# A change to a kernel

A Trainium2 kernel in raw Bass. Each change is traced through the code before it is run; then its result is given, and at the end why.

## The inputs

From the reference program:

~~~python
kernel_name = 'mk_gps_d1_gnn_r8_bff6d9'
~~~

The reference program's inputs, by name, type and shape:

~~~text
x: float32 [384, 1024]
src: int32 [12288]
dst: int32 [12288]
edge_type_5: int32 [12288]
L0_gnn_edge_type_weights: float32 [4]
L0_gnn_wq: float32 [1024, 1024]
L0_gnn_bq: float32 [1024]
L0_gnn_wk: float32 [1024, 1024]
L0_gnn_bk: float32 [1024]
L0_gnn_wv: float32 [1024, 1024]
L0_gnn_bv: float32 [1024]
L0_gnn_wiq: float32 [1024, 1024]
L0_gnn_biq: float32 [1024]
L0_gnn_wik: float32 [1024, 1024]
L0_gnn_bik: float32 [1024]
L0_gnn_wiv: float32 [1024, 1024]
L0_gnn_biv: float32 [1024]
L0_gnn_wo: float32 [1024, 1024]
L0_gnn_bo: float32 [1024]
L0_mix_Wq: float32 [1024, 1024]
L0_mix_bq: float32 [1024]
L0_mix_Wk: float32 [1024, 1024]
L0_mix_bk: float32 [1024]
L0_mix_Wv: float32 [1024, 1024]
L0_mix_bv: float32 [1024]
L0_mix_Wo: float32 [1024, 1024]
L0_mix_bo: float32 [1024]
L0_ffn_base_W: float32 [1024, 1024]
L0_ffn_base_b: float32 [1024]
L0_ffn_disc_mu: float32 [8, 1024]
L0_ffn_disc_sigma: float32 [8, 1024]
L0_ffn_down_W: float32 [8, 1024, 64]
L0_ffn_down_b: float32 [8, 64]
L0_ffn_up_W: float32 [8, 64, 1024]
L0_ffn_up_b: float32 [8, 1024]
L0_ffn_conv_W: float32 [8, 1024, 1024]
L0_ffn_conv_b: float32 [8, 1024]
~~~

## The kernel

This version passes the check below. Parts that the changes do not touch are left out, as marked.

~~~python
from contextlib import ExitStack
import concourse.bass as bass
from concourse import mybir
F32 = mybir.dt.float32
F32R = mybir.dt.float32r
BF16 = mybir.dt.bfloat16
F16 = mybir.dt.float16
I32 = mybir.dt.int32
U32 = mybir.dt.uint32
ALU = mybir.AluOpType
ACT = mybir.ActivationFunctionType
X = mybir.AxisListType.X
ds = bass.ds
P = 128
N = 384
D = 1024
NT = N // P
KB = D // P
HD = 64
HALF = 512
E = 12288
CH = E // P
GCH = CH // 2
CJ = 3
EXPERTS = 8
R = 64
EPS = 1e-5
SCALE = 1.0 / HD ** 0.5
ABSENT = -1e30
SLOTS = 3
A_BASE = [4 * m for m in range(6)]
B_BASE = [24, 24, 0]
TAIL = [(b % 3, (32, 32, 8)[b % 3] + b // 3) for b in range(32)]
E_AT = [16, 17, 18, 19, 20, 21, 22, 26]
V_AT = [23, 24, 25, 27, 28, 29, 30, 31]
DVE_SPLITS = (25, 28, 30, 31)
C_USES, E_USES, V_USES = TAIL[:16], [TAIL[i] for i in E_AT], [TAIL[i] for i in V_AT]
SCORE_BANKS = ((2, 3, 4), (5, 6, 2))
TURN_BANKS = (5, 6, 4)
C_BANKS = ((3, 4, 5), (0, 1, 2))
E_BANKS = ((4, 5, 3), (0, 1, 2))
LN_BANKS = (6, 0, 2)
C_ID, C_IOTA, C_TRI, C_POW, C_ONES, C_EIDX, C_ONE, C_ALL = 0, 128, 512, 640, 736, 864, 872, 1000
def gps_layer(nc, x, out, weights, conv, down, upT, up_b, down_b, conv_b, disc, bias_cols,
              rows, edge_weights, edge_rows, edge_cols, consts):
    with ExitStack() as ctx:
        def sb(name, shape, dt):
            return ctx.enter_context(nc.sbuf_tensor(name, shape, dt))
        def sem(name):
            return ctx.enter_context(nc.semaphore(name))
        key_dram = nc.dram_tensor("key_dram", [CH, P], F32, kind="Internal").ap()
        raw = [sb(f"raw{s}", [P, D], F32) for s in range(SLOTS)]
        w_hi = [sb(f"w_hi{s}", [P, D], F32R) for s in range(SLOTS)]
        w_lo = [sb(f"w_lo{s}", [P, D], F32R) for s in range(SLOTS)]
        xT = [sb(f"xT_{c}", [P, KB, N], F32R) for c in ("hi", "lo")]
        T0 = [sb(f"T0_{c}", [P, KB, N], F32R) for c in ("hi", "lo")]
# ... lines 57 to 61 left out
        U = sb("U", [P, 6 * D], F32)
# ... lines 63 to 115 left out
        PS = ctx.enter_context(nc.psum_tensor("PS", [P, 8, HALF], F32))
# ... lines 117 to 138 left out
        w_in = [sem(f"w_in{s}") for s in range(SLOTS)]
        hi_ready = [sem(f"hi_ready{s}") for s in range(SLOTS)]
        lo_ready = [sem(f"lo_ready{s}") for s in range(SLOTS)]
        w_used = [sem(f"w_used{s}") for s in range(SLOTS)]
        keys_zeroed = sem("keys_zeroed")
# ... lines 144 to 176 left out
        k_flipped = sem("k_flipped")
# ... lines 178 to 197 left out
        feat_hi = sem("feat_hi")
        feat_ready = sem("feat_ready")
        coeff_done = sem("coeff_done")
        mixv_ready = sem("mixv_ready")
# ... lines 202 to 216 left out
        loss_step = sem("loss_step")
        loss_sum = sem("loss_sum")
        idx_ready = sem("idx_ready")
        small_in = sem("small_in")
        convb_in = sem("convb_in")
        down_hi = sem("down_hi")
        down_ready = sem("down_ready")
        aug_hi = sem("aug_hi")
        aug_ready = sem("aug_ready")
        aug_zero = sem("aug_zero")
        hdown_done = sem("hdown_done")
        hlow_ready = sem("hlow_ready")
        h_step = sem("h_step")
        hT_hi = sem("hT_hi")
        hT_ready = sem("hT_ready")
        pc_hi = sem("pc_hi")
        pc_ready = sem("pc_ready")
        y_done = sem("y_done")
        y_ready = sem("y_ready")
        stored = sem("stored")
        block = ctx.enter_context(nc.Block())
        @block.sync
        def _(sp):
            def load_weights(slot, use, src):
                sp.wait_ge(lo_ready[slot], use + 1)
                sp.dma_start(raw[slot][:], src).then_inc(w_in[slot], 16)
            for t in range(NT):
                sp.dma_start(x_rows[:, t, :], x[t * P:(t + 1) * P, :]).then_inc(x_in[t], 16)
            for m in range(6):
                with sp.Fori(0, KB // 2) as i:
                    for s in range(2):
                        load_weights(s, A_BASE[m] + i, weights[ds(i * 2 + (8 * m + s), 1)]
                                     .rearrange("a p n -> (a p) n"))
                    if m < 4:
                        for s in range(2):
                            sp.wait_ge(key_out, 16)
                            sp.wait_ge(xt_done, NT)
                            sp.wait_ge(live_ready, i * 2 + (8 * m + s + 1))
                            sp.dma_start(key_row[:, s, :],
                                         key_dram[ds(i * 2 * CJ + CJ * (8 * m + s), CJ), :]
                                         .rearrange("c e -> (c e)").partition_broadcast(P)
                                         ).then_inc(key_in[s], 16)
            with sp.Fori(0, KB) as j:
                load_weights(0, B_BASE[0] + j, weights[ds(j + 48, 1)].rearrange("a p n -> (a p) n"))
                sp.wait_ge(v_turned, j + 1)
                for s in range(2):
                    sp.wait_ge(bank_free[s], 1 + 24)
                sp.dma_start(v_cur, V2[:, ds(j, 1), :].rearrange("p a n -> p (a n)")).then_inc(v_in, 16)
                for t in (1, 2):
                    load_weights(t, B_BASE[t] + j, weights[ds(j + (48 + 8 * t), 1)]
                                 .rearrange("a p n -> (a p) n"))
            for b, (s, use) in enumerate(C_USES + E_USES[:7]):
                load_weights(s, use, weights[72 + b])
            sp.wait_ge(idx_ready, 1)
            expert = sp.value_load(pick_i[0:1, 0:1], min_val=0, max_val=EXPERTS - 1)
            sp.dma_start(raw_down, down[ds(expert, 1)].rearrange("a p k r -> (a p) k r")).then_inc(small_in, 16)
            sp.dma_start(raw_up, upT[ds(expert, 1)].rearrange("a p k r -> (a p) k r")).then_inc(small_in, 16)
            sp.dma_start(raw_upb, up_b[ds(expert, 1)].rearrange("a p k -> (a p) k")).then_inc(small_in, 16)
            sp.dma_start(raw_downb[0:R, :], down_b[ds(expert, 1)].rearrange("a r o -> (a r) o")).then_inc(small_in, 16)
            for b, (s, use) in enumerate(V_USES):
                if b == 3:
                    sp.dma_start(conv_row, conv_b[ds(expert, 1)].rearrange("a d -> (a d)").partition_broadcast(P)
                                 ).then_inc(convb_in, 16)
                    load_weights(*E_USES[7], weights[72 + 23])
                load_weights(s, use, conv[ds(expert * 8 + b, 1)].rearrange("a p n -> (a p) n"))
            for half in range(2):
                c = slice(half * HALF, (half + 1) * HALF)
                for t in range(NT):
                    sp.wait_ge(y_ready, half * NT + t + 1)
                    sp.dma_start(out[t * P:(t + 1) * P, c], x_rows[:, t, c]).then_inc(stored, 16)
            sp.wait_ge(stored, 16 * 2 * NT)
        @block.gpsimd
        def _(pool):
            def split_lo(slot, use):
                pool.wait_ge(hi_ready[slot], use + 1)
                pool.tensor_tensor(w_lo[slot][:], raw[slot][:], w_hi[slot][:].bitcast(F32),
                                   ALU.subtract).then_inc(lo_ready[slot], 1)
            given = [(lo_ready[s], 1) for s in range(SLOTS)] + [(w_used[s], 1) for s in range(SLOTS)] + [
                (live_ready, 2), (bank_free[0], 1), (bank_free[1], 1), (hot_used, 2), (v_turned, 1), (score_read, 1),
                (mixv_ready, 1), (mix_ready, 1), (o_summed, 1)]
            for n, (s, k) in enumerate(given):
                pool.memset(tiny[:, n:n + 1], 0.0).then_inc(s, k)
            split_lo(0, 0)
            pool.wait_ge(key_calc, 1)
            pool.dma_start(key_dram, erow[:, 0:P]).then_inc(key_out, 16)
            for m in range(6):
                with pool.Fori(0, KB // 2) as i:
                    split_lo(1, A_BASE[m] + i)
                    split_lo(0, A_BASE[m] + i + 1)
            def flip_k(j):
                pool.wait_ge(lo_ready[0], B_BASE[0] + j + 2)
                for h in range(2):
                    pool.tensor_copy(k_hi2[h][64 * (1 - h):64 * (2 - h), :],
                                     K2[64 * h:64 * h + 64, ds(j, 1), :].rearrange("p a n -> p (a n)")
                                     ).then_inc(k_flipped, 1)
                    pool.wait_ge(k_flipped, j * 2 + (h + 1))
            def pair(j, last):
                split_lo(1, B_BASE[1] + j)
                split_lo(2, B_BASE[2] + j)
                pool.wait_ge(feat_hi, j + 1)
                pool.tensor_tensor(feat[1][:], sq_q, feat[0][:].bitcast(F32),
                                   ALU.subtract).then_inc(feat_ready, 1)
                split_lo(0, B_BASE[0] + j + 1)
                if not last:
                    pool.wait_ge(score_done, j * 6 + 6)
                    flip_k(j + 1)
            for s in range(2):
                pool.wait_ge(bank_free[s], 1 + 24)
            flip_k(0)
            with pool.Fori(0, KB - 1) as j:
                pair(j, False)
            pair(KB - 1, True)
            pool.wait_ge(ql_ready, 2 * KB)
            pool.dma_start(row_bo, rows.partition_broadcast(P)).then_inc(rows_in, 16)
            pool.wait_ge(ol_ready, KB)
            pool.wait_ge(ml_ready, KB)
            pool.dma_start(x_rows, x.rearrange("(t p) d -> p t d", p=P)).then_inc(xr_in, 16)
            for b in range(1, 32):
                if b not in DVE_SPLITS:
                    split_lo(*TAIL[b])
        @block.scalar
        def _(act):
            def split_hi(slot, use):
                act.wait_ge(w_in[slot], use * 16 + 16)
                act.wait_ge(w_used[slot], use + 1)
                act.activation(w_hi[slot][:], raw[slot][:], ACT.Copy).then_inc(hi_ready[slot], 1)
            def guess_rstd(n):
                t = n % NT
                act.wait_ge(var_ready, n + 1)
                act.activation(rstd[:, 1, t:t + 1], rstd[:, 0, t:t + 1], ACT.Sqrt).then_inc(rstd_guess, 1)
            def norm_rows(which, done):
                guess_rstd(NT * which)
                if which:
                    split_hi(*E_USES[1])
                guess_rstd(NT * which + 1)
                act.wait_ge(rstd_ready, NT * which + 2)
                act.activation(xn_rows[:, 1, :], x_rows[:, 1, :], ACT.Identity, scale=rstd[:, 2, 1:2],
                               bias=rstd[:, 3, 1:2]).then_inc(done, 1)
                guess_rstd(NT * which + 2)
            def turned(t):
                b = LN_BANKS[t]
                return PS[:, b:b + 2, :].rearrange("p b (k n) -> p (b k) n", k=4), slice(t * P, (t + 1) * P)
            act.dma_start(cst[:], consts).then_inc(cst_in, 16)
            act.dma_start(ew[:], edge_weights.partition_broadcast(P)).then_inc(const_in, 16)
            act.dma_start(erow_i, edge_rows).then_inc(edges_in, 16)
            act.dma_start(ecol_i, edge_cols).then_inc(edges_in, 16)
            act.dma_start(bias[:], bias_cols).then_inc(const_in, 16)
            act.dma_start(disc_in[:], disc).then_inc(const_in, 16)
            norm_rows(0, xn_mid)
            split_hi(0, 0)
            for t in range(NT):
                act.wait_ge(xt_turned, t + 1)
                src, r = turned(t)
                act.activation(xT[0][:, :, r], src, ACT.Copy).then_inc(xt_hi, 1)
            def table_out(dst, done):
                for t in range(NT):
                    last = act.activation(dst[:, t, :], PS[:, 2 + t, 0:N], ACT.Copy)
                last.then_inc(done, 1)
            act.wait_ge(const_in, 48)
            for m in range(6):
                dst = [T0, T1, Q2, T0, K2, V2][m]
                with act.Fori(0, KB // 2) as i:
                    for s in range(2):
                        split_hi(1 - s, A_BASE[m] + i + s)
                        act.wait_ge(w_used[s], A_BASE[m] + i + 2)
                        plain = m in (2, 4, 5)
                        act.activation((dst if plain else dst[0])[:, ds(i * 2 + s, 1), :]
                                       .rearrange("p a n -> p (a n)"), PS[:, s, 0:N], ACT.Identity,
                                       bias=bias[:, ds(i * 2 + (8 * m + s), 1)]
                                       ).then_inc(bank_free[s] if plain else evac_hi, 1)
                if m == 0:
                    act.wait_ge(prep, 9)
                    act.activation(ew_t[:, 0:4], ew_t[:, 0:4], ACT.Exp).then_inc(aprep, 1)
                    act.wait_ge(aprep, 1)
                    act.activation(ew_t[:, 0:4], ew_t[:, 0:4], ACT.Ln, bias=1.0).then_inc(aprep, 1)
                    act.wait_ge(cst_in, 16)
                    act.activation(head_ones[:], cst[:, C_ONES:C_ONES + P], ACT.Copy).then_inc(aprep, 1)
                if m == 1:
                    act.wait_ge(table_done, 1)
                    table_out(mask, table1_read)
                if m == 3:
                    act.wait_ge(table_done, 2)
                    table_out(table2, table2_read)
            def split_qk(j):
                own = [slice(64 * h, 64 * h + 64) for h in range(2)]
                for dst, src in ((q_both, Q2), (k_hi2, K2)):
                    for h in range(2):
                        act.activation(dst[h][own[h], :],
                                       src[own[h], ds(j, 1), :].rearrange("p a n -> p (a n)"),
                                       ACT.Copy).then_inc(qk_hi, 1)
            def pair(j, last):
                split_hi(1, B_BASE[1] + j)
                act.wait_ge(w_used[0], B_BASE[0] + j + 2)
                act.activation(sq_q, PS[:, 0, 0:N], ACT.Square, bias=bias[:, ds(j + 6 * KB, 1)]).then_inc(sq_done, 1)
                act.wait_ge(v_turned, j + 2)
                act.activation(vs[:, :, :, 0:HD], PS[:, 7, 0:N].rearrange("p (t h d) -> p t h d", t=NT, h=2),
                               ACT.Copy).then_inc(vh_ready, 1)
                for h in range(2):
                    act.wait_ge(nmax_ready, j * 2 + (h + 1))
                    for t in range(NT):
                        act.activation(prob[:, h, t, :], prob[:, h, t, :], ACT.Exp, bias=nmax[:, h, t:t + 1],
                                       scale=SCALE, accum_out=ssum[:, h, t:t + 1]).then_inc(exp_done, 1)
                    if h == 0:
                        split_hi(2, B_BASE[2] + j)
                def turned_hi(h):
                    for t in range(NT):
                        act.wait_ge(prob_turned, j * 6 + (3 * h + t + 1))
                        if h:
                            act.wait_ge(pv_done, j * 2 + 1)
                        act.activation(probT[0][:, t, :], PS[:, TURN_BANKS[t], 0:N], ACT.Copy).then_inc(pT_hi, 1)
                def pv_copy(h):
                    act.wait_ge(pv_done, j * 2 + (h + 1))
                    rows_in_psum = slice(64 * (1 - h), 64 * (1 - h) + 64)
                    act.activation(pv_low[64 * h:64 * h + 64, :], PS[rows_in_psum, 7, 0:N],
                                   ACT.Copy).then_inc(pv_copied, 1)
                turned_hi(0)
                act.wait_ge(sq_summed, j + 1)
                act.activation(sq_q, sq_q, ACT.Exp, scale=-0.5).then_inc(feat_exp, 1)
                act.wait_ge(feat_exp, j + 1)
                act.activation(feat[0][:], sq_q, ACT.Copy).then_inc(feat_hi, 1)
                split_hi(0, B_BASE[0] + j + 1)
                pv_copy(0)
                turned_hi(1)
                if not last:
                    split_qk(j + 1)
                act.wait_ge(w_used[2], B_BASE[2] + j + 2)
                act.activation(mix_v, PS[:, 0, 0:N], ACT.Identity, bias=bias[:, ds(j + 8 * KB, 1)]).then_inc(mixv_ready, 1)
                act.wait_ge(mix_ready, j + 2)
                act.activation(T1[0][:, ds(j, 1), :].rearrange("p a n -> p (a n)"), mix_v, ACT.Copy).then_inc(mh_ready, 1)
                pv_copy(1)
                act.wait_ge(o_summed, j * 2 + 3)
                act.activation(T0[0][:, ds(j, 1), :].rearrange("p a n -> p (a n)"), attn_o, ACT.Copy).then_inc(oh_ready, 1)
# ... lines 449 to 478 left out
        def _(dve):
# ... lines 480 to 485 left out
            def step(ins):
                normed[0] += 1
                ins.then_inc(norm_step, 1)
                dve.wait_ge(norm_step, normed[0])
            def row_stats(which, t):
                for c in range(2):
                    dve.bn_stats(stats[:, t, c, :], x_rows[:, t, c * HALF:(c + 1) * HALF]).then_inc(norm_step, 1)
                normed[0] += 2
                dve.wait_ge(norm_step, normed[0])
                step(dve.bn_aggr(mv[:, t, :], stats[:, t, :, :].rearrange("p c s -> p (c s)")))
                dve.tensor_scalar(rstd[:, 0, t:t + 1], mv[:, t, 1:2], EPS, None, ALU.add).then_inc(var_ready, 1)
            def row_norm(which, t, done):
# ... lines 498 to 506 left out
                if t != 1:
                    dve.tensor_scalar(xn_rows[:, t, :], x_rows[:, t, :], mv[:, t, 0:1], z,
                                      ALU.subtract, ALU.mult).then_inc(done, 1)
            def turned(t):
                b = LN_BANKS[t]
                return PS[:, b:b + 2, :].rearrange("p b (k n) -> p (b k) n", k=4), slice(t * P, (t + 1) * P)
# ... lines 513 to 532 left out
            for t in range(NT):
                dve.wait_ge(xt_hi, t + 1)
                src, r = turned(t)
                dve.tensor_tensor(xT[1][:, :, r], src, xT[0][:, :, r].bitcast(F32),
                                  ALU.subtract).then_inc(xt_done, 1)
            dve.wait_ge(const_in, 48)
            dve.tensor_scalar(ew_t[:, 0:4], ew[:], -1.0, None, ALU.mult).then_inc(prep, 1)
            dve.wait_ge(prep, 7)
            dve.tensor_tensor(ew_t[:, 0:4], ew_t[:, 0:4], ew[:], ALU.min).then_inc(prep, 1)
            dve.tensor_scalar(ew_t[:, 4:8], ew[:], 0.0, None, ALU.max).then_inc(prep, 1)
            src_c, dst_c, type_c = (ecol[:, c * CH:(c + 1) * CH] for c in range(3))
            dve.scalar_tensor_tensor(out=ekey[:], in0=src_c, scalar=float(N), in1=dst_c,
                                     op0=ALU.mult, op1=ALU.add).then_inc(prep, 1)
            dve.tensor_scalar(digit[0], type_c, 1.0, 1.0, ALU.is_equal, ALU.mult).then_inc(prep, 1)
            dve.tensor_scalar(digit[1], type_c, 2.0, 2.0, ALU.is_equal, ALU.mult).then_inc(prep, 1)
            dve.tensor_scalar(digit[2], type_c, 3.0, 4.0, ALU.is_equal, ALU.mult).then_inc(prep, 1)
            dve.tensor_scalar(digit[3], type_c, 4.0, 8.0, ALU.is_ge, ALU.mult).then_inc(prep, 1)
            dve.tensor_scalar(digit[4], type_c, 0.0, 8.0, ALU.is_le, ALU.mult).then_inc(prep, 1)
            for c in range(1, 5):
                dve.wait_ge(prep, 14 + c)
                dve.tensor_tensor(digit[0], digit[0], digit[c], ALU.add).then_inc(prep, 1)
            dve.wait_ge(prep, 19)
            dve.tensor_tensor(digit[0], digit[0], cst[:, C_POW:C_POW + CH], ALU.mult).then_inc(prep, 1)
            mu, sg = disc_in[:, 0], disc_in[:, 1]
            dve.tensor_tensor(dterm[:, 3], sg, sg, ALU.mult).then_inc(prep, 1)
            dve.wait_ge(prep, 21)
            dve.reciprocal(dterm[:, 0], dterm[:, 3]).then_inc(prep, 1)
            dve.wait_ge(prep, 22)
            dve.tensor_tensor(dterm[:, 1], dterm[:, 0], mu, ALU.mult).then_inc(prep, 1)
            dve.wait_ge(prep, 23)
            dve.tensor_tensor(dterm[:, 2], dterm[:, 1], mu, ALU.mult).then_inc(prep, 1)
            dve.wait_ge(prep, 24)
            for m in range(4):
                dst = [T0, T1, None, T0][m]
                splits_before = [0, 8, 0, 16][m]
                with dve.Fori(0, KB // 2) as i:
                    for s in range(2):
                        job = i * 2 + (8 * m + s)
                        ch0 = i * 2 * CJ + CJ * (8 * m + s)
                        dve.wait_ge(key_in[s], i * 16 + (64 * m + 16))
                        for c in range(CJ):
                            if c:
                                dve.wait_ge(dup_ready, job * CJ + c)
                            dve.scalar_tensor_tensor(
                                out=key_junk, in0=key_row[:, s, c * P:(c + 1) * P], scalar=ekey[:, ds(ch0 + c, 1)],
                                in1=tri, op0=ALU.is_equal, op1=ALU.mult,
                                accum_out=dup[:, ds(ch0 + c, 1)]).then_inc(dup_ready, 1)
                        dve.wait_ge(dup_ready, job * CJ + CJ)
                        these = ds(ch0, CJ)
                        dve.scalar_tensor_tensor(out=live_w[:, these], in0=dup[:, these], scalar=0.0,
                                                 in1=etype[:, these], op0=ALU.is_equal,
                                                 op1=ALU.mult).then_inc(live_ready, 1)
                        dve.wait_ge(hot_used, job + 1)
                        for c in range(CJ):
                            dve.tensor_scalar(dst_hot[:, s, c, :], iota16[:], ecol[:, ds(ch0 + (c + CH), 1)], None,
                                              ALU.is_equal).then_inc(hot_ready, 1)
                        dve.wait_ge(live_ready, job + 3)
                        for c in range(CJ):
                            dve.tensor_scalar(src_hot[:, s, c, :], iota16[:], ecol[:, ds(ch0 + c, 1)],
                                              live_w[:, ds(ch0 + c, 1)], ALU.is_equal,
                                              ALU.mult).then_inc(hot_ready, 1)
                        if dst:
                            dve.wait_ge(evac_hi, i * 2 + (splits_before + s + 1))
                            j1 = ds(i * 2 + s, 1)
                            dve.scalar_tensor_tensor(
                                out=dst[1][:, j1, :].rearrange("p a n -> p (a n)"), in0=PS[:, s, 0:N],
                                scalar=bias[:, ds(job, 1)],
                                in1=dst[0][:, j1, :].rearrange("p a n -> p (a n)").bitcast(F32),
                                op0=ALU.add, op1=ALU.subtract).then_inc(bank_free[s], 1)
            dve.wait_ge(table2_read, 1)
            dve.wait_ge(table1_read, 1)
            dve.wait_ge(aprep, 2)
            dve.tensor_tensor(ew[:], ew_t[:, 0:4], ew_t[:, 4:8], ALU.add).then_inc(prep, 1)
            dve.wait_ge(prep, 25)
            dve.tensor_scalar(ew[:], ew[:], 1.0 / SCALE, None, ALU.mult).then_inc(prep, 1)
            dve.wait_ge(prep, 26)
            masks = [0]
            def masked(ins):
                masks[0] += 1
                ins.then_inc(mask_step, 1)
                dve.wait_ge(mask_step, masks[0])
            for t in range(NT):
                last = dve.copy_predicated(mask[:, t, :], PS[:, 2 + t, 0:N].bitcast(U32), table2[:, t, :])
            masked(last)
            masked(dve.tensor_scalar(codes.bitcast(I32), mask[:].bitcast(I32), 23, 3,
                                     ALU.logical_shift_right, ALU.bitwise_and))
            masked(dve.tensor_scalar(mask[:], mask[:], 0.0, ABSENT, ALU.is_equal, ALU.mult))
            for w in range(4):
                masked(dve.tensor_scalar(pick, codes.bitcast(I32), float(w), ew[:, w:w + 1],
                                         ALU.is_equal, ALU.mult))
                masked(dve.tensor_tensor(mask[:], mask[:], pick, ALU.add))
            def split_qk(j):
                own = [slice(64 * h, 64 * h + 64) for h in range(2)]
                for h in range(2):
                    dve.wait_ge(qk_hi, j * 4 + (h + 1))
                    dve.tensor_tensor(q_both[h][own[1 - h], :], Q2[own[h], ds(j, 1), :].rearrange("p a n -> p (a n)"),
                                      q_both[h][own[h], :].bitcast(F32), ALU.subtract).then_inc(ql_ready, 1)
                for h in range(2):
                    dve.wait_ge(qk_hi, j * 4 + (h + 3))
                    dve.tensor_tensor(k_lo0[h][own[h], :], K2[own[h], ds(j, 1), :].rearrange("p a n -> p (a n)"),
                                      k_hi2[h][own[h], :].bitcast(F32), ALU.subtract).then_inc(kl_ready, 1)
            def pair(j, last):
                def softmax_in(h):
                    for t in range(NT):
                        dve.wait_ge(score_done, j * 6 + (3 * h + t + 1))
                        dve.memset(tiny[:, 16 + 3 * h + t:17 + 3 * h + t], 0.0)
                        dve.tensor_tensor_reduce(prob[:, h, t, :], PS[:, SCORE_BANKS[h][t], 0:N], mask[:, t, :], 1.0,
                                                 3.0 * ABSENT, ALU.add, ALU.max,
                                                 smax[:, h, t:t + 1]).then_inc(score_read, 1)
                    dve.wait_ge(score_read, j * 6 + (3 * h + 4))
                    dve.tensor_scalar(nmax[:, h, :], smax[:, h, :], -SCALE, None, ALU.mult).then_inc(nmax_ready, 1)
                def normalise(h):
                    dve.wait_ge(exp_done, j * 6 + (3 * h + 3))
                    dve.reciprocal(rsum[:, h, :], ssum[:, h, :]).then_inc(recip_done, 1)
                    dve.wait_ge(recip_done, j * 2 + (h + 1))
                    for t in range(NT):
                        dve.tensor_scalar(prob[:, h, t, :], prob[:, h, t, :], rsum[:, h, t:t + 1], None,
                                          ALU.mult).then_inc(prob_ready, 1)
                def turned_lo(h):
                    for t in range(NT):
                        dve.wait_ge(pT_hi, j * 6 + (3 * h + t + 1))
                        dve.tensor_tensor(probT[1][:, t, :], PS[:, TURN_BANKS[t], 0:N],
                                          probT[0][:, t, :].bitcast(F32), ALU.subtract).then_inc(pT_ready, 1)
                def pv_sum(h):
                    r = slice(64 * h, 64 * h + 64)
                    dve.wait_ge(pv_copied, j * 2 + (h + 1))
                    dve.tensor_tensor(attn_o[r, :], PS[r, 7, 0:N], pv_low[r, :], ALU.add).then_inc(o_summed, 1)
                softmax_in(0)
                softmax_in(1)
                dve.wait_ge(vh_ready, j + 1)
                dve.tensor_tensor(vs[:, :, :, HD:P], PS[:, 7, 0:N].rearrange("p (t h d) -> p t h d", t=NT, h=2),
                                  vs[:, :, :, 0:HD].bitcast(F32), ALU.subtract).then_inc(vs_ready, 1)
                normalise(0)
                dve.wait_ge(w_used[1], B_BASE[1] + j + 2)
                dve.tensor_scalar(sq_k, PS[:, 1, 0:N], bias[:, ds(j + 7 * KB, 1)], None, ALU.add).then_inc(k_step, 1)
                dve.wait_ge(k_step, j * 2 + 1)
                dve.tensor_tensor(sq_k, sq_k, sq_k, ALU.mult).then_inc(k_step, 1)
                dve.wait_ge(k_step, j * 2 + 2)
                dve.wait_ge(sq_done, j + 1)
                dve.tensor_tensor(sq_q, sq_q, sq_k, ALU.add).then_inc(sq_summed, 1)
                turned_lo(0)
                normalise(1)
                pv_sum(0)
                turned_lo(1)
                if not last:
                    split_qk(j + 1)
                dve.wait_ge(coeff_done, j + 1)
                dve.wait_ge(mixv_ready, j + 2)
                dve.tensor_tensor(mix_v, PS[:, 2, 0:N], mix_v, ALU.mult).then_inc(mix_ready, 1)
                dve.wait_ge(mh_ready, j + 1)
                j1 = ds(j, 1)
                dve.tensor_tensor(T1[1][:, j1, :].rearrange("p a n -> p (a n)"), mix_v,
                                  T1[0][:, j1, :].rearrange("p a n -> p (a n)").bitcast(F32),
                                  ALU.subtract).then_inc(ml_ready, 1)
                pv_sum(1)
                dve.wait_ge(oh_ready, j + 1)
                dve.tensor_tensor(T0[1][:, j1, :].rearrange("p a n -> p (a n)"), attn_o,
                                  T0[0][:, j1, :].rearrange("p a n -> p (a n)").bitcast(F32),
                                  ALU.subtract).then_inc(ol_ready, 1)
            split_qk(0)
            with dve.Fori(0, KB - 1) as j:
                pair(j, False)
            pair(KB - 1, True)
            dve.wait_ge(rows_in, 16)
            dve.wait_ge(xr_in, 16)
            for r in range(2):
                if r:
                    dve.wait_ge(res_ready, NT)
                for t in range(NT):
                    dve.tensor_tensor(x_rows[:, t, :], x_rows[:, t, :], row_bo[:, r, :], ALU.add).then_inc(res_ready, 1)
            dve.wait_ge(res_ready, 2 * NT)
            def add_sums(half, t):
                c = slice(half * HALF, (half + 1) * HALF)
                if t < NT - 1:
                    dve.wait_ge(c_done, half * (NT - 1) + t + 1)
                else:
                    slot, use = C_USES[8 * half + 7]
                    dve.wait_ge(w_used[slot], use + 2)
                dve.tensor_tensor(x_rows[:, t, c], PS[:, C_BANKS[half][t], :], x_rows[:, t, c],
                                  ALU.add).then_inc(x2_ready, 1)
            for t in range(NT):
                add_sums(0, t)
            for t in range(2):
                add_sums(1, t)
                dve.wait_ge(x2_ready, NT + t + 1)
                row_stats(1, t)
                if t == 0:
                    row_norm(1, 0, x2n_ready)
            add_sums(1, 2)
            row_norm(1, 1, x2n_ready)
            dve.wait_ge(x2_ready, 2 * NT)
            row_stats(1, 2)
            row_norm(1, 2, x2n_ready)
            for t in range(NT):
                dve.wait_ge(x2_hi, t + 1)
                src, r = turned(t)
                dve.tensor_tensor(xT[1][:, :, r], src, xT[0][:, :, r].bitcast(F32),
                                  ALU.subtract).then_inc(x2_done, 1)
            dve.memset(t0l[:, 0:2 * D].bitcast(F32), 0.0).then_inc(aug_zero, 1)
            dve.memset(hT[0][R:P, :].bitcast(F32), 0.0)
            dve.memset(hT[1][R:P, :].bitcast(F32), 0.0).then_inc(aug_zero, 1)
            dve.wait_ge(aug_zero, 2)
            dve.memset(hT[0][R:R + 1, :].bitcast(F32), 1.0).then_inc(aug_zero, 1)
            dve.wait_ge(x2_copied, NT)
            dve.tensor_reduce(moments[:, 0, :], xn_T, X, ALU.add).then_inc(moment_done, 1)
            for k in range(KB):
                if k:
                    dve.wait_ge(moment_done, k + 1)
                dve.tensor_tensor_reduce(sq_junk, xn_T[:, k, :], xn_T[:, k, :], 1.0, 0.0, ALU.mult, ALU.add,
                                         moments[:, 1, k:k + 1]).then_inc(moment_done, 1)
            ls = [0]
            def lstep(ins):
                ls[0] += 1
                ins.then_inc(loss_step, 1)
                dve.wait_ge(loss_step, ls[0])
            dve.wait_ge(moment_done, KB + 1)
            lstep(dve.tensor_scalar(moments[:, 2, :], moments[:, 1, :], 1.0 / N, None, ALU.mult))
            lstep(dve.tensor_scalar(moments[:, 3, :], moments[:, 0, :], -2.0 / N, None, ALU.mult))
            m2 = moments[:, 2:3, :].broadcast_to([P, EXPERTS, KB])
            m1 = moments[:, 3:4, :].broadcast_to([P, EXPERTS, KB])
            lstep(dve.tensor_tensor(dterm[:, 3], dterm[:, 0], m2, ALU.mult))
            lstep(dve.tensor_tensor(dterm[:, 4], dterm[:, 1], m1, ALU.mult))
            lstep(dve.tensor_tensor(dterm[:, 3], dterm[:, 3], dterm[:, 4], ALU.add))
            lstep(dve.tensor_tensor(dterm[:, 3], dterm[:, 3], dterm[:, 2], ALU.add))
            lstep(dve.tensor_reduce(loss[:, 0, :], dterm[:, 3], X, ALU.add))
            dve.wait_ge(loss_sum, 1)
            lstep(dve.tensor_copy(loss[:, 1, :], PS[:, 7, 0:EXPERTS]))
            lstep(dve.tensor_reduce(loss[:, 2, 0:1], loss[:, 1, :], X, ALU.min))
            lstep(dve.tensor_scalar(loss[:, 3, :], loss[:, 1, :], loss[:, 2, 0:1], 100.0, ALU.is_gt, ALU.mult))
            lstep(dve.tensor_tensor(loss[:, 3, :], loss[:, 3, :], eidx, ALU.add))
            lstep(dve.tensor_reduce(loss[:, 4, 0:1], loss[:, 3, :], X, ALU.min))
            lstep(dve.tensor_scalar(loss[:, 4, 0:1], loss[:, 4, 0:1], float(EXPERTS - 1), None, ALU.min))
            dve.tensor_copy(pick_i[:], loss[:, 4, 0:1]).then_inc(idx_ready, 1)
            for t in range(NT):
# ... lines 767 to 771 left out
            dve.wait_ge(down_hi, 1)
            dve.tensor_tensor(wd[:, :, R:P], raw_down, wd[:, :, 0:R].bitcast(F32), ALU.subtract).then_inc(down_ready, 1)
            dve.wait_ge(aug_hi, 2)
            dve.tensor_tensor(aug[1][:, :, 0:R], raw_up, aug[0][:, :, 0:R].bitcast(F32), ALU.subtract).then_inc(aug_ready, 1)
            dve.tensor_tensor(aug[1][:, :, R:R + 1], raw_upb.unsqueeze(2), aug[0][:, :, R:R + 1].bitcast(F32),
                              ALU.subtract).then_inc(aug_ready, 1)
            def split_lo(b):
                s, use = TAIL[b]
                dve.wait_ge(hi_ready[s], use + 1)
                dve.tensor_tensor(w_lo[s][:], raw[s][:], w_hi[s][:].bitcast(F32),
                                  ALU.subtract).then_inc(lo_ready[s], 1)
            split_lo(25)
            dve.wait_ge(convb_in, 16)
            dve.wait_ge(res_ready, 3 * NT)
            for t in range(NT):
                dve.tensor_tensor(x_rows[:, t, :], x_rows[:, t, :], conv_row, ALU.add).then_inc(res_ready, 1)
            def split_p(half):
                c = slice(half * HALF, (half + 1) * HALF)
                dve.wait_ge(pc_hi, half + 1)
                dve.tensor_tensor(pc[1][:, c], PS[:, 6 + half, :], pc[0][:, c].bitcast(F32), ALU.subtract).then_inc(pc_ready, 1)
            split_lo(28)
            dve.wait_ge(hlow_ready, 1)
            dve.tensor_tensor(h_sum[0:R, :], PS[0:R, 7, 0:N], h_low[0:R, :], ALU.add).then_inc(h_step, 1)
            dve.wait_ge(h_step, 1)
            dve.tensor_scalar(h_sum[0:R, :], h_sum[0:R, :], raw_downb[0:R, :], 0.0, ALU.add, ALU.max).then_inc(h_step, 1)
            dve.wait_ge(hT_hi, 1)
            dve.tensor_tensor(hT[1][0:R, :], h_sum[0:R, :], hT[0][0:R, :].bitcast(F32), ALU.subtract).then_inc(hT_ready, 1)
            split_lo(30)
            split_p(0)
            split_lo(31)
            def final_rows(half):
                c = slice(half * HALF, (half + 1) * HALF)
                for t in range(NT):
                    dve.wait_ge(y_done, half * NT + t + 1)
                    dve.tensor_tensor(x_rows[:, t, c], PS[:, E_BANKS[half][t], :], x_rows[:, t, c],
                                      ALU.add).then_inc(y_ready, 1)
# ... lines 808 to 812 left out
        def _(pe):
            def turn(t, turned):
                for k in range(KB):
                    last = pe.transpose(PS[:, LN_BANKS[t] + k // 4, (k % 4) * P:(k % 4 + 1) * P],
                                        xn_rows[:, t, k * P:(k + 1) * P], ident)
                last.then_inc(turned, 1)
            def column_job(slot, use, src, bank, ks=range(KB)):
                o = PS[:, bank, 0:N]
                pe.wait_ge(hi_ready[slot], use + 1)
                for k in ks:
                    wh = w_hi[slot][:, k * P:(k + 1) * P]
                    pe.matmul(o, wh, src[0][:, k, :], start=(k == 0), stop=False)
                    pe.matmul(o, wh, src[1][:, k, :], start=False, stop=False)
                pe.wait_ge(lo_ready[slot], use + 2)
                for k in ks:
                    wl = w_lo[slot][:, k * P:(k + 1) * P]
                    last = pe.matmul(o, wl, src[0][:, k, :], start=False, stop=(k == KB - 1))
                if ks[-1] == KB - 1:
                    last.then_inc(w_used[slot], 1)
            def rows_of(bank, src, weights_in, part, slot, kp, k2, t, start, stop):
                return pe.matmul(bank, src[part][:, 2 * kp + k2, t * P:(t + 1) * P],
                                 weights_in[slot][:, k2 * HALF:(k2 + 1) * HALF], start=start, stop=stop)
            def row_block(slot, use, src, banks, kp, first):
                pe.wait_ge(hi_ready[slot], use + 1)
                for part in range(2):
                    for k2 in range(2):
                        for t in range(NT):
                            rows_of(banks[t], src, w_hi, part, slot, kp, k2, t,
                                    first and part == 0 and k2 == 0, False)
                pe.wait_ge(lo_ready[slot], use + 2)
                for k2 in range(2):
                    for t in range(NT):
                        last = rows_of(banks[t], src, w_lo, 0, slot, kp, k2, t, False, False)
                last.then_inc(w_used[slot], 1)
            def row_tile(bank, src, t, kp, slots, first, final):
                lasts = []
                for n, slot in enumerate(slots):
                    for k2 in range(2):
                        for part in range(2):
                            rows_of(bank, src, w_hi, part, slot, kp + n, k2, t,
                                    first and n == 0 and k2 == 0 and part == 0, False)
                    for k2 in range(2):
                        last = rows_of(bank, src, w_lo, 0, slot, kp + n, k2, t, False,
                                       final and n == 1 and k2 == 1)
                    lasts.append(last)
                return lasts
            def split_ready(slots_and_uses):
                for slot, use in slots_and_uses:
                    pe.wait_ge(hi_ready[slot], use + 1)
                    pe.wait_ge(lo_ready[slot], use + 2)
            pe.wait_ge(cst_in, 16)
            pe.wait_ge(xn_ready, 1)
# ... lines 865 to 902 left out
            with pe.Fori(0, KB) as j:
                pe.wait_ge(mixv_ready, j + 1)
                column_job(0, B_BASE[0] + j, xT, 0)
                pe.wait_ge(v_in, j * 16 + 16)
                pe.wait_ge(o_summed, j * 2 + 1)
# ... lines 908 to 914 left out
                for h in range(2):
                    for t in range(NT):
# ... lines 917 to 920 left out
                        pe.matmul(bank, q_both[h][:, r], k_lo0[h][:], start=False,
                                  stop=True).then_inc(score_done, 1)
                column_job(1, B_BASE[1] + j, xT, 1)
                def turn_probs(h):
                    pe.wait_ge(prob_ready, j * 6 + (3 * h + 3))
                    for m in range(NT):
                        bank = TURN_BANKS[m]
                        if h:
                            pe.wait_ge(pT_ready, j * 6 + (m + 1))
                        for t in range(NT):
                            last = pe.transpose(PS[:, bank, t * P:(t + 1) * P],
                                                prob[:, h, t, m * P:(m + 1) * P], ident)
                        last.then_inc(prob_turned, 1)
                def pv(h):
                    pe.wait_ge(pT_ready, j * 6 + (3 * h + 3))
                    for m in range(NT):
                        for part in range(2):
                            last = pe.matmul(PS[:, 7, 0:N], vs[:, m, h, :], probT[part][:, m, :],
                                             start=(m == 0 and part == 0), stop=(m == NT - 1 and part == 1))
                    last.then_inc(pv_done, 1)
                pe.wait_ge(score_read, j * 6 + 7)
                turn_probs(0)
                pe.wait_ge(sq_done, j + 1)
                column_job(2, B_BASE[2] + j, xT, 0, range(0, KB // 2 + 1))
                pe.wait_ge(vs_ready, j + 1)
                pv(0)
                pe.wait_ge(feat_hi, j + 1)
                pe.matmul(PS[:, 2, 0:N], head_ones[:], feat[0][:], start=True, stop=False)
                pe.wait_ge(feat_ready, j + 1)
                pe.matmul(PS[:, 2, 0:N], head_ones[:], feat[1][:], start=False, stop=True).then_inc(coeff_done, 1)
                turn_probs(1)
                column_job(2, B_BASE[2] + j, xT, 0, range(KB // 2 + 1, KB))
                pe.wait_ge(o_summed, j * 2 + 2)
                pv(1)
# ... lines 955 to 990 left out
            def y_sums(half):
                c = slice(half * HALF, (half + 1) * HALF)
                pe.wait_ge(pc_ready, half + 1)
                for t in range(NT):
                    r = slice(t * P, (t + 1) * P)
                    o = PS[:, E_BANKS[half][t], :]
                    pe.matmul(o, hT[0][:, r], pc[0][:, c], start=False, stop=False)
                    pe.matmul(o, hT[1][:, r], pc[0][:, c], start=False, stop=False)
                    pe.matmul(o, hT[0][:, r], pc[1][:, c], start=False, stop=True).then_inc(y_done, 1)
            def x_down():
                pe.wait_ge(down_ready, 1)
                for k in range(KB):
                    for part in range(2):
                        last = pe.matmul(PS[:, 7, 0:N], wd[:, k, :], xT[part][:, k, :],
                                         start=(k == 0 and part == 0), stop=(k == KB - 1 and part == 1))
                last.then_inc(hdown_done, 1)
            pe.wait_ge(aug_ready, 2)
            for b, (s, use) in enumerate(V_USES):
                half, kp = b // 4, b % 4
                o = PS[:, 6 + half, :]
# ... lines 1011 to 1017 left out
                if b == 4:
                    pe.wait_ge(h_step, 1)
                pe.wait_ge(hi_ready[s], use + 1)
                for k2 in range(2):
                    for part in range(2):
                        pe.matmul(o, aug[part][:, 2 * kp + k2, :], w_hi[s][:, k2 * HALF:(k2 + 1) * HALF],
                                  start=(kp == 0 and k2 == 0 and part == 0), stop=False)
                pe.wait_ge(lo_ready[s], use + 2)
                for k2 in range(2):
                    last = pe.matmul(o, aug[0][:, 2 * kp + k2, :], w_lo[s][:, k2 * HALF:(k2 + 1) * HALF],
                                     start=False, stop=(kp == 3 and k2 == 1))
                last.then_inc(w_used[s], 1)
            y_sums(1)
def columns(w):
    return w.reshape(KB, P, KB, P).transpose(2, 1, 0, 3).reshape(KB, P, D)
def halves(w):
    return w.reshape(4, 2, P, 2, HALF).transpose(3, 0, 2, 1, 4).reshape(8, P, D)
def kernel(**inputs):
# ... lines 1036 to 1076 left out
    args = {k: nc.dram_tensor(k, v.shape, mybir.dt.from_np(v.dtype), kind="ExternalInput").ap()
            for k, v in arrays.items()}
    out = nc.dram_tensor("out", (N, D), F32, kind="ExternalOutput").ap()
# ... lines 1080 to 1083 left out
~~~

## The check

Each version is built for the chip and then run in the instruction-level simulator with its race detector on. The run must end, and the outputs must be finite and agree with the reference within bounds. A version can fail by a data race, a semaphore race, a deadlock, NaN or inf, wrong values, a read of memory that it has not written, or a refusal by the build. The simulator fills memory that was never written with NaN and refuses most reads of bytes that still belong to an earlier tile. The race detector takes semaphore waits and drains, with what follows from them, as order. Queue order serves between TensorE's matmuls and transposes, except in the row-tile case below; on another engine it does not order a compute instruction's write after an earlier compute instruction's read, whatever the distance. It also counts as data races, when nothing orders them, two engines on one PSUM bank and 32-partition quadrant, reads included; two matmuls from different row tiles of one tiling mode into one bank and quadrant; and two Pool instructions in which different Q7 cores both read or both write the same 16 partitions, the cores being counted from each operand's start partition. A wait on an engine's compute instruction covers its earlier compute instructions. Most reads of SBUF or PSUM bytes last written under another tensor's name are refused, padding included.

## Change 1, to the kernel above

~~~diff
--- before.py
+++ after.py
@@ -304,24 +304,22 @@
                     split_lo(1, A_BASE[m] + i)
                     split_lo(0, A_BASE[m] + i + 1)
             def flip_k(j):
-                pool.wait_ge(lo_ready[0], B_BASE[0] + j + 2)
                 for h in range(2):
                     pool.tensor_copy(k_hi2[h][64 * (1 - h):64 * (2 - h), :],
                                      K2[64 * h:64 * h + 64, ds(j, 1), :].rearrange("p a n -> p (a n)")
                                      ).then_inc(k_flipped, 1)
                     pool.wait_ge(k_flipped, j * 2 + (h + 1))
             def pair(j, last):
-                split_lo(1, B_BASE[1] + j)
-                split_lo(2, B_BASE[2] + j)
                 pool.wait_ge(feat_hi, j + 1)
                 pool.tensor_tensor(feat[1][:], sq_q, feat[0][:].bitcast(F32),
                                    ALU.subtract).then_inc(feat_ready, 1)
-                split_lo(0, B_BASE[0] + j + 1)
                 if not last:
+                    pool.wait_ge(feat_ready, j + 1)
                     pool.wait_ge(score_done, j * 6 + 6)
                     flip_k(j + 1)
             for s in range(2):
                 pool.wait_ge(bank_free[s], 1 + 24)
+            pool.wait_ge(lo_ready[0], B_BASE[0] + 2)
             flip_k(0)
             with pool.Fori(0, KB - 1) as j:
                 pair(j, False)
@@ -621,6 +619,10 @@
                 masked(dve.tensor_scalar(pick, codes.bitcast(I32), float(w), ew[:, w:w + 1],
                                          ALU.is_equal, ALU.mult))
                 masked(dve.tensor_tensor(mask[:], mask[:], pick, ALU.add))
+            def split_weights(slot, use):
+                dve.wait_ge(hi_ready[slot], use + 1)
+                dve.tensor_tensor(w_lo[slot][:], raw[slot][:], w_hi[slot][:].bitcast(F32),
+                                  ALU.subtract).then_inc(lo_ready[slot], 1)
             def split_qk(j):
                 own = [slice(64 * h, 64 * h + 64) for h in range(2)]
                 for h in range(2):
@@ -657,12 +659,14 @@
                     r = slice(64 * h, 64 * h + 64)
                     dve.wait_ge(pv_copied, j * 2 + (h + 1))
                     dve.tensor_tensor(attn_o[r, :], PS[r, 7, 0:N], pv_low[r, :], ALU.add).then_inc(o_summed, 1)
+                split_weights(1, B_BASE[1] + j)
                 softmax_in(0)
                 softmax_in(1)
                 dve.wait_ge(vh_ready, j + 1)
                 dve.tensor_tensor(vs[:, :, :, HD:P], PS[:, 7, 0:N].rearrange("p (t h d) -> p t h d", t=NT, h=2),
                                   vs[:, :, :, 0:HD].bitcast(F32), ALU.subtract).then_inc(vs_ready, 1)
                 normalise(0)
+                split_weights(2, B_BASE[2] + j)
                 dve.wait_ge(w_used[1], B_BASE[1] + j + 2)
                 dve.tensor_scalar(sq_k, PS[:, 1, 0:N], bias[:, ds(j + 7 * KB, 1)], None, ALU.add).then_inc(k_step, 1)
                 dve.wait_ge(k_step, j * 2 + 1)
@@ -673,6 +677,7 @@
                 turned_lo(0)
                 normalise(1)
                 pv_sum(0)
+                split_weights(0, B_BASE[0] + j + 1)
                 turned_lo(1)
                 if not last:
                     split_qk(j + 1)
~~~

### Trace

1. Hunks in order.
- Pool `flip_k`: loses `wait_ge(lo_ready[0], B_BASE[0] + j + 2)`. Touches `k_hi2`, `K2`, `k_flipped`.
- Pool `pair`: loses three splits (slots 1, 2, 0; `raw`, `w_hi`, `w_lo`, `hi_ready`, `lo_ready`) and gains `wait_ge(feat_ready, j + 1)` when not last.
- Before `flip_k(0)`: `wait_ge(lo_ready[0], B_BASE[0] + 2)`, that is 26.
- DVE: new `split_weights`, called with (1, 24+j) before `softmax_in(0)`, (2, j) after `normalise(0)`, and (0, 25+j) after `pv_sum(0)`.

2. Counts on `lo_ready`. `given` adds 1 to each slot. In phase A Pool splits slot 0 for uses 0 to 24 and slot 1 for uses 0 to 23, which gives 26, 25, 1. DVE then splits slot 1 uses 24..31, slot 2 uses 0..7 and slot 0 uses 25..32, ending at 33, 9, 34. The tail starts at b = 1: `TAIL[1]` = (1, 32), `TAIL[2]` = (2, 8), `TAIL[3]` = (0, 33). Each use is split exactly once, and PE's `wait_ge(lo_ready[slot], use + 2)` finds the same numbers as before.

3. Can a wait on `lo_ready` be met by the wrong engine's increment, now that Pool and DVE share it?
- Slot 1, first handover: DVE's use 24 waits `hi_ready[1]` 25. ACT's `split_hi` waits `w_in[1]` 400, and SP's load waits `lo_ready[1]` 25, which needs Pool's use 23. The chain is complete.
- Slot 0: DVE's use 25 goes back to SP waiting for 26, which is Pool's use 24. So Pool's own wait for 26 is met by Pool's increments alone.
- Slot 2: use 0 goes back to SP waiting for 1, the `given` memset.
- Handover back: Pool's use 32 on slot 1 needs SP's wait for 33, DVE's last. Pool also waits `ol_ready` KB, later on DVE than all its pair splits.
Every increment is ordered after the previous one on its semaphore.

4. Data on the weight slots. Does DVE overwrite `w_lo` while PE reads it? `hi_ready` at use+1 follows ACT's `w_used[slot]` >= use+1, which is PE's last matmul of use−1. Is `raw` reloaded under DVE's read? SP waits `lo_ready[slot]` use+1, after that read completes. `w_hi` is rewritten only after that reload. The operands (`raw` F32, `w_hi` bitcast, output `w_lo` F32R) are SBUF tensors of full partitions, as in DVE's tail `split_lo`; both inputs start at partition 0, so the Trainium skill's hazard of two SBUF inputs in different quadrants does not arise.

5. What did the removed `flip_k` wait order? For flip j+1 its value is 27+j, exactly Pool's own split of slot 0 use 25+j. It separated full-partition work from a copy whose operands start at different partitions. The Trainium skill says consecutive Pool instructions are no barrier between Q7 cores, and asks for a wait on the producer's semaphore. The copy for h = 0 reads partitions 0..63 and writes 64..127; for h = 1 the reverse, so different cores meet the same partitions.

6. Are the new neighbours separated? Pool's stream is now: split (0, 24), wait 26, flip 0 with a `k_flipped` wait after each half (1, 2), feat 0, wait `feat_ready` 1, wait `score_done` 6, flip 1 (waits 3, 4), feat 1, and so on. At j = 3 the wait is `feat_ready` 4 before flip 4. At j = 6 it is 7 before flip 7, with k_flipped 15 and 16. Pair 7 has feat 7 and no flip after it; the tail splits use the same start partition. `feat_ready` has no `given` increment and only Pool raises it, so j+1 means feat j itself. The wait for 26 also covers split (1, 23). No adjacent pair is unwaited.

7. What other order went with Pool's removed `hi_ready` waits?
- `feat[1]` rewritten at j while PE reads it from j−1: feat j waits `feat_hi` j+1; before that on ACT comes `w_used[0]` 26+j, PE's column job at j, after its `feat[1]` matmul of j−1.
- `sq_q` overwritten by ACT's Square at j+1 while Pool reads it: ACT waits `w_used[0]` 27+j; PE reaches that job after its `feat_ready` j+1 wait. The same line protects `feat[0]`.
- `k_hi2` in flip j+1 against PE's scores: `score_done` j*6+6 remains. `K2` is complete by the two `bank_free` 25 waits.
- PE's wait on `k_flipped` is in left-out lines. The old split preceded its flip, so `lo_ready[0]` at 26+j never covered flip j for PE; nothing printed relied on it.

8. The `row_bo` DMA: could it start too early now? Where it lies is left out. Its `ql_ready` 16 wait remains, and Pool first passes `feat_hi` 8, which on ACT follows `split_hi(1, 31)`, `split_hi(2, 7)` and the `w_used[0]` 33 wait. The only order lost is with `split_hi(0, 32)`, its load and Pool's splits. Those touch slot buffers only.

9. Deadlock in pair 0. DVE's first split needs ACT `split_hi(1, 24)`, ACT's first act in the pair; its load waits on SP for `v_turned` 1 and `bank_free` 25, met before the pair. PE runs column job 0 (`lo_ready[0]` 26), scores, then column job 1 needing `lo_ready[1]` 26, which DVE has given. DVE's softmax needs only scores. `split_weights(2, 0)` needs `hi_ready[2]` 1: ACT runs it after the h = 0 exps, which need `nmax_ready` 1, already produced. PE needs `lo_ready[2]` 2 in the first half of job 2, after `turn_probs(0)`, which uses `normalise(0)`, issued before the split. DVE's next `w_used[1]` 26 is job 1, not job 2.

10. The slot 0 split: it needs `hi_ready[0]` 26. ACT issues `split_hi(0, 25)` after `feat_hi` and before `pv_copy(0)`; DVE has just waited `pv_copied` 1 in `pv_sum(0)`, so this is already passed. Its load is SP's iteration 1, needing `lo_ready[0]` 26, met by Pool. PE wants `lo_ready[0]` 27 only in pair 1.

11. Middle and last trips. At j = 3, SP loads (0, 27) after `lo_ready[0]` 28, given by DVE in pair 2; load (2, 3) needs `lo_ready[2]` 4, also pair 2. At j = 7, (0, 32) is loaded by the first of `C_USES`, after SP's loop, and waits 33, given by DVE in pair 6. Pool's feat 7 needs `feat_hi` 8 only, so `coeff_done` 8 follows. No cycle appears.

12. PSUM: the new DVE instructions touch none. The DVE and PE bank waits (`score_read`, `w_used[1]`, `sq_done`, `pT_ready`, `o_summed`) are unchanged. The arithmetic is the same subtraction, and DVE already performs it in the tail.

13. Weighing: no fault was found. The riskiest new access is DVE's `w_lo` write sharing `lo_ready` with Pool, closed by SP's `sp.wait_ge(lo_ready[slot], use + 1)` through ACT's `hi_ready`. Next is the Pool flip after feat, closed by `pool.wait_ge(feat_ready, j + 1)`. The forecast is a pass.

Verdict before the run: it passes the check (chance of passing: 90 in 100).

### Result

The version passed the check. It also gave the right result on a Trainium2 chip.

## Why change 1 passed

A near version failed with a data race:

~~~text
RaceCondition: Serialization hazard (Pool instruction with Q7 core 4 writing SBUF partitions 64-79 then Pool instruction with Q7 core 0 writing SBUF partitions 64-79): the earlier instruction is Pool instruction #73 and engine Pool is only synchronized with Pool instructions through #72 when the current instruction issues; two Q7 cores both reading, or both writing, the same 16 SBUF partitions at the same time can corrupt data and hang the Pool engine (seen on trn2 hardware). Make the Pool engine wait for the earlier instruction's completion before it issues the current one.
Earlier instruction:
[cut]
~~~

From that version to this one:

~~~diff
--- before.py
+++ after.py
@@ -305,5 +305,4 @@
                     split_lo(0, A_BASE[m] + i + 1)
             def flip_k(j):
-                pool.wait_ge(lo_ready[0], B_BASE[0] + j + 2)
                 for h in range(2):
                     pool.tensor_copy(k_hi2[h][64 * (1 - h):64 * (2 - h), :],
@@ -316,8 +315,10 @@
                                    ALU.subtract).then_inc(feat_ready, 1)
                 if not last:
+                    pool.wait_ge(feat_ready, j + 1)
                     pool.wait_ge(score_done, j * 6 + 6)
                     flip_k(j + 1)
             for s in range(2):
                 pool.wait_ge(bank_free[s], 1 + 24)
+            pool.wait_ge(lo_ready[0], B_BASE[0] + 2)
             flip_k(0)
             with pool.Fori(0, KB - 1) as j:
~~~

The easiest place to break was the step on Pool from the `feat[1]` subtraction to the next `flip_k`. The subtraction covers all partitions from start 0, so Q7 core 4 writes 64–79. The h = 0 copy writes `k_hi2[0][64:128]`, a start of 64, so core 0 writes 64–79. The message states the rule: Pool must wait for the earlier instruction before issuing one in which another core writes the same 16 partitions. The GPSIMD skill page likewise says consecutive Pool instructions are no barrier between cores.

In the starting kernel, flip j+1 waited `lo_ready[0]` 27+j, the count of Pool's own `split_lo(0, B_BASE[0] + j + 1)`. That split followed the subtraction, so its wait covered both. With the split on DVE, 27+j is raised by DVE, whose split waits only for `hi_ready[0]`, which says nothing about the subtraction. The near version kept that wait, and the detector found Pool synchronised only "through #72" with #73 open. The message names no source lines, and counting the printed Pool instructions does not settle in which pair the `feat[1]` subtraction #73 lies.

Here `pool.wait_ge(feat_ready, j + 1)` waits for Pool's own increment. `pool.wait_ge(lo_ready[0], B_BASE[0] + 2)`, 26, covers the last phase-A split before `flip_k(0)`.

The trace in hindsight. Steps 5 and 6 decided it: the removed wait's second duty, and `feat_ready` taking it over.

Two false details, neither affecting the finding. Step 11: `lo_ready[0]` 28 is "given by DVE in pair 2"; pair j ends at 27+j, so 28 comes in pair 1. Step 6: "No adjacent pair is unwaited"; tail splits such as `TAIL[1]` (slot 1) and `TAIL[2]` (slot 2) wait only on `hi_ready`, harmless because both start at partition 0.

The pass settles, for the checker, the shared `lo_ready` counts and the deadlock walk. Step 8 rested partly on left-out lines (where `row_bo` lies), as did step 7's remark on PE's `k_flipped` wait.

To carry over. When work moves off Pool, check whether a remaining Pool wait on its semaphore also fenced earlier Pool instructions. If another engine now raises that count without having waited for those instructions, operands with different start partitions, where different Q7 cores both read or both write the same 16 partitions, need a wait on Pool's own completion or an explicit drain.
